# A change to a kernel

A Trainium2 kernel in Tile for eight cores. Each change is traced through the code before it is run; then its result is given, and at the end why.

## The inputs

From the reference program:

~~~python
kernel_name = 'mk_perceiver_d1_seqx_r2_feef65'
~~~

The reference program's inputs, by name, type and shape, before any split over the cores:

~~~text
x: bfloat16 [1, 256, 512]
ctx_1024: bfloat16 [1, 25088, 512]
L0_xattn_Wq_c: bfloat16 [512, 512]
L0_xattn_bq_c: bfloat16 [512]
L0_xattn_Wk_s: bfloat16 [512, 512]
L0_xattn_bk_s: bfloat16 [512]
L0_xattn_Wv_s: bfloat16 [512, 512]
L0_xattn_bv_s: bfloat16 [512]
L0_xattn_Wq_s: bfloat16 [512, 512]
L0_xattn_bq_s: bfloat16 [512]
L0_xattn_Wk_c: bfloat16 [512, 512]
L0_xattn_bk_c: bfloat16 [512]
L0_xattn_Wv_c: bfloat16 [512, 512]
L0_xattn_bv_c: bfloat16 [512]
L0_xattn_Wg: bfloat16 [512, 1024]
L0_xattn_bg: bfloat16 [512]
L0_attn_Wq: bfloat16 [512, 1024]
L0_attn_bq: bfloat16 [1024]
L0_attn_Wk: bfloat16 [512, 1024]
L0_attn_bk: bfloat16 [1024]
L0_attn_Wv: bfloat16 [512, 1024]
L0_attn_bv: bfloat16 [1024]
L0_attn_Wo: bfloat16 [1024, 512]
L0_ffn_gate_w: bfloat16 [512, 32]
L0_ffn_shared_gate_w: bfloat16 [512, 1024]
L0_ffn_shared_up_w: bfloat16 [512, 1024]
L0_ffn_shared_down_w: bfloat16 [1024, 512]
L0_ffn_routed_gate_w: bfloat16 [32, 512, 1024]
L0_ffn_routed_up_w: bfloat16 [32, 512, 1024]
L0_ffn_routed_down_w: bfloat16 [32, 1024, 512]
~~~

## The kernel

This version passes the check below.

~~~python
import numpy as np
import ml_dtypes
from contextlib import ExitStack
from concourse import mybir, bass
BF = mybir.dt.bfloat16
F32 = mybir.dt.float32
AF = mybir.ActivationFunctionType
ALU = mybir.AluOpType
AX = mybir.AxisListType
R8 = ("core_a", "core_b", "hbm")
GROUPS = [list(range(8))]
EPS = 1e-5
SC = 1.0 / float(np.sqrt(512.0))
def input_shard_spec():
    return {
        "ctx_1024": (None, R8, None),
        "L0_xattn_Wk_s": (None, R8),
        "L0_xattn_Wq_s": (None, R8),
        "L0_xattn_Wv_s": (R8, None),
        "L0_xattn_Wv_c": (R8, None),
        "L0_xattn_Wg": (R8, None),
        "L0_attn_Wq": (None, R8),
        "L0_attn_Wk": (None, R8),
        "L0_attn_Wv": (None, R8),
        "L0_attn_bq": (R8,),
        "L0_attn_bk": (R8,),
        "L0_attn_bv": (R8,),
        "L0_ffn_shared_gate_w": (None, R8),
        "L0_ffn_shared_up_w": (None, R8),
        "L0_ffn_shared_down_w": (R8, None),
        "L0_ffn_routed_gate_w": (R8, None, None),
        "L0_ffn_routed_up_w": (R8, None, None),
        "L0_ffn_routed_down_w": (R8, None, None),
    }
def _tables():
    p = np.arange(128)
    ident = np.eye(128)
    avg = np.full((128, 128), 1.0 / 512.0)
    neg = np.where(p[None, :] > p[:, None], -1e30, 0.0)
    upper = (p[:, None] < p[None, :]).astype(np.float64)
    ones = np.ones((128, 128))
    sel_o = (p[:, None] % 16 == np.arange(16)[None, :]).astype(np.float64)
    sel_f = np.concatenate(
        [(np.arange(32)[None, :] == 16 * a + p[:, None] % 16) for a in range(2)], 1
    ).astype(np.float64)
    pair = np.zeros((128, 32))
    pair[np.arange(64), np.arange(64) // 2] = 0.5
    irow = np.zeros((128, 32))
    irow[0] = 256.0 * (np.arange(32) - 64)
    tb = np.concatenate([avg, 0 * avg, neg, upper, ones, sel_o, sel_f, pair, irow], 1)
    s = np.arange(128)
    tf = np.zeros((8, 128, 160), np.float32)
    for r in range(8):
        tf[r, :, :128] = ((4 * r + s // 32) * 256 + s % 32 - 64 * 256)[None, :]
        tf[r, :, 128:] = (np.arange(32) - 64)[None, :]
    return ident.astype(ml_dtypes.bfloat16), tb.astype(ml_dtypes.bfloat16), tf
def kernel(tc, ins, outs):
    nc = tc.nc
    ident_np, tb_np, tf_np = _tables()
    ident_d = nc.inline_tensor(ident_np, name="c_ident")
    tb_d = nc.inline_tensor(tb_np, name="c_tb")
    tf_d = nc.inline_tensor(tf_np, name="c_tf")
    X = lambda n: ins["L0_xattn_" + n]
    A = lambda n: ins["L0_attn_" + n]
    Fw = lambda n: ins["L0_ffn_" + n]
    ctx_d = ins["ctx_1024"][0]
    x_d = ins["x"][0]
    es = ExitStack()
    sb = es.enter_context(tc.sbuf_pool(name="sb", bufs=1))
    ps = es.enter_context(tc.psum_pool(name="ps", bufs=1))
    ov = es.enter_context(tc.sbuf_pool(name="ov", bufs=1))
    BASE = {"1": 0, "2": 33280, "3": 33280 + 25600, "4": 33280 + 51200}
    LIM = {"1": 33280, "2": 25600, "3": 25600, "4": 16384}
    used = {}
    def T(shape, dt, name, reg=None):
        if reg is None:
            return sb.tile(shape, dt, name=name)
        size = int(np.prod(shape[1:])) * (4 if dt == F32 else 2)
        off = used.get(reg, 0)
        used[reg] = off + (size + 31) // 32 * 32
        assert used[reg] <= LIM[reg[0]], (reg, used[reg])
        return ov.tile(shape, dt, name=name, offset=BASE[reg[0]] + off)
    def acc(name, shape=(128, 512), dt=F32, tag="acc"):
        return ps.tile(list(shape), dt, name=name, tag=tag, bufs=2)
    def tpt(name, shape=(128, 1024), dt=BF):
        return ps.tile(list(shape), dt, name=name, tag="tp", bufs=2)
    def smt(name, shape, dt=F32):
        return ps.tile(list(shape), dt, name=name, tag="sm", bufs=2)
    chain = []
    def load(out, in_, throttle=0, after=None):
        i = nc.sync.dma_start(out=out, in_=in_)
        if after is not None:
            tc.add_manual_dep(
                i.ins,
                after.ins.name,
                mybir.DependencyInfo(mybir.DependencyClass.Sync, mybir.DependencyReason.DATA),
                reason="order",
            )
        if throttle and len(chain) >= throttle:
            tc.add_manual_dep(
                i.ins,
                chain[-throttle].ins.name,
                mybir.DependencyInfo(mybir.DependencyClass.Sync, mybir.DependencyReason.DATA),
                reason="throttle",
            )
        chain.append(i)
        return i
    def coll(o, i, stream, **kw):
        with tc.collective(replica_groups=GROUPS, shared_outs=[o], sems=1, stream=stream) as cc:
            inc = cc.remote_dma_broadcast_einops(o, i, remote_sem=cc.sems[0], **kw)
            cc.wait_inc(cc.sems[0], inc, acquire=[o])
    mm = nc.tensor.matmul
    V = nc.vector
    S = nc.scalar
    warm = T([128, 512], BF, "warm")
    V.memset(warm[:], 0.0)
    tiny = T([128, 1], F32, "tiny")
    epsc = T([128, 1], F32, "epsc")
    nc.gpsimd.memset(epsc[:], EPS)
    nc.scalar.preload_act_table_set("natural_log_exp_and_others")
    S.activation(out=tiny[:], in_=epsc[:], func=AF.Ln)
    es.enter_context(tc.manual_schedule(engines={mybir.EngineType.PE, mybir.EngineType.SP}))
    wps = smt("wps", (128, 512))
    for j in range(9):
        mm(wps[:], warm[:, 0:128], warm[:], start=True, stop=True)
    ident = T([128, 128], BF, "ident")
    x_sb = T([128, 2, 512], BF, "x_sb")
    wqc = T([128, 4, 512], BF, "wqc", "1")
    wkc = T([128, 4, 512], BF, "wkc", "1")
    ctxT = T([128, 4, 3136], BF, "ctxT", "1")
    ctx = T([128, 25, 512], BF, "ctx", "2")
    Ssb = T([128, 2, 3136], F32, "Ssb", "3")
    wks = T([128, 4, 64], BF, "wks")
    wqs = T([128, 4, 65], BF, "wqs")
    rows = T([4, 128], BF, "rows")
    rows2 = T([8, 128], BF, "rows2")
    brow = T([1, 3, 512], BF, "brow")
    tb = T([128, 784], BF, "tb")
    tf = T([128, 160], F32, "tf")
    x_own = T([32, 512], BF, "x_own")
    ctxr = T([64, 512], BF, "ctxr")
    wv = T([64, 2048], BF, "wv")
    load(x_sb[:], x_d.rearrange("(a p) h -> p a h", p=128))
    load(wks[:], X("Wk_s").rearrange("(k p) c -> p k c", p=128))
    load(ident[:], ident_d[:, :])
    load(wqc[:], X("Wq_c").rearrange("(k p) c -> p k c", p=128))
    def load_ctx(p, after=None, throttle=0):
        load(
            ctx[:, 2 * p:2 * p + 2, :],
            ctx_d[0:3072, :].rearrange("(p a) h -> p a h", p=128)[:, 2 * p:2 * p + 2, :],
            throttle, after,
        )
    load(rows[0:4, :], X("bq_c").rearrange("(k p) -> k p", p=128))
    load(ctxr[:], ctx_d.rearrange("(i n) h -> i n h", n=98)[:, 48:50, :])
    load_ctx(0)
    load_ctx(1)
    load(wqs[:, :, 0:64], X("Wq_s").rearrange("(k p) c -> p k c", p=128))
    for off, b, n in ((0, X("bq_s"), 4), (4, A("bq"), 1), (5, A("bk"), 1), (6, A("bv"), 1)):
        load(rows2[off:off + n, :], b.rearrange("(k p) -> k p", p=128))
    load(wkc[:], X("Wk_c").rearrange("(k p) c -> p k c", p=128))
    avg = tb[:, 0:128]
    neg = tb[:, 128:384]
    upper = tb[:, 384:512]
    ones = tb[:, 512:640]
    sel_o = tb[:, 640:656]
    sel_f = tb[:, 656:720].rearrange("p (a c) -> p a c", a=2)
    pair = tb[:, 720:752]
    irow = tb[0:1, 752:784]
    def rsqrt(t, n):
        S.activation(out=t, in_=t, func=AF.Ln, bias=epsc[0:n])
        return S.activation(out=t, in_=t, func=AF.Exp, scale=-0.5)
    kz = [T([128, 256], BF, "kz%d" % h) for h in range(2)]
    nc.gpsimd.memset(kz[0][64:128, :], 0.0)
    nc.gpsimd.memset(kz[1][0:64, :], 0.0)
    def ln_tok(out, in_, tag):
        st = T([128, 6], F32, "st" + tag)
        mv = T([128, 2], F32, "mv" + tag)
        V.bn_stats(out=st[:], in_=in_)
        V.bn_aggr(out=mv[:], in_=st[:])
        rs = T([128, 1], F32, "rs" + tag)
        S.activation(out=rs[:], in_=mv[:, 1:2], func=AF.Ln, bias=epsc[:])
        S.activation(out=rs[:], in_=rs[:], func=AF.Exp, scale=-0.5)
        V.tensor_scalar(out=out, in0=in_, scalar1=mv[:, 0:1], scalar2=rs[:], op0=ALU.subtract, op1=ALU.mult)
    def fold(wa, wb, tag):
        n = 64 if tag == "q" else 65
        pt = smt("fa" + tag, (128, 4, n))
        for h in range(4):
            for o in range(4):
                mm(pt[:, h, :], wa[:, o, 128 * h:128 * h + 128], wb[:, o, :], start=(o == 0), stop=(o == 3))
        w = T([128, 4, n], BF, "fw" + tag)
        if tag == "q":
            S.copy(out=w[:], in_=pt[:])
        else:
            V.tensor_copy(out=w[:], in_=pt[:])
        return w
    xn = T([128, 2, 512], BF, "xn")
    xnT = T([128, 4, 256], BF, "xnT")
    cols = T([128, 16], F32, "cols")
    colb = T([128, 16], BF, "colb")
    for a in range(2):
        ln_tok(xn[:, a, :], x_sb[:, a, :], "x%d" % a)
    fa = fold(wqc, wks, "q")
    for a in range(2):
        tp = tpt("tpx%d" % a, (128, 4, 128))
        for k in range(4):
            nc.tensor.transpose(tp[:, k, :], xn[:, a, 128 * k:128 * k + 128], ident[:])
        V.tensor_copy(out=xnT[:, :, 128 * a:128 * a + 128], in_=tp[:])
    tpb = smt("tpb", (128, 4), BF)
    nc.tensor.transpose(tpb[:], rows[:, :], ident[0:4, 0:4])
    V.tensor_copy(out=colb[:, 0:4], in_=tpb[:])
    mxc = T([128, 2, 7], F32, "mxc")
    lc = T([128, 2, 7], F32, "lc")
    nm = [T([128, 2], F32, "nm%d" % j) for j in range(2)]
    O = [acc("O%d" % a, tag="O") for a in range(2)]
    Pt = {}
    def perm(ap, k):
        return ap.rearrange("p (c k) -> p k c", k=4)[:, k]
    def width(c):
        return 512 if c < 6 else 64
    def do_T(p, eng):
        n2 = 2 if p < 12 else 1
        rowsn = 128 if p < 12 else 64
        tp = tpt("tpc%d" % p, (128, 2, 4, 128))
        for tt in range(n2):
            for k in range(4):
                nc.tensor.transpose(
                    tp[:, tt, k, 0:rowsn], perm(ctx[0:rowsn, 2 * p + tt, :], k), ident[0:rowsn, 0:rowsn]
                )
        if p < 12:
            o = ctxT[:, :, 256 * p:256 * p + 256].rearrange("p k (t c) -> p t k c", t=2)
            i = tp[:]
        else:
            o = ctxT[:, :, 3072:3136]
            i = tp[:, 0, :, 0:64]
        if eng == "a":
            S.copy(out=o, in_=i)
        else:
            V.tensor_copy(out=o, in_=i)
    def do_S(c, mid=()):
        w = width(c)
        for a in range(2):
            if a and mid:
                do_T(*mid)
            sp = acc("sc%d_%d" % (c, a))
            for k in range(4):
                mm(sp[:, 0:w], QT[:, k, 128 * a:128 * a + 128], ctxT[:, k, 512 * c:512 * c + w], start=(k == 0), stop=(k == 3))
            V.tensor_scalar(
                out=Ssb[:, a, 512 * c:512 * c + w], in0=sp[:, 0:w], scalar1=1.0, scalar2=-3e38,
                op0=ALU.mult, op1=ALU.max, accum_out=mxc[:, a, c:c + 1],
            )
    def do_max(j, c1):
        V.tensor_reduce(out=nm[j][:], in_=mxc[:, :, 0:c1], axis=AX.X, op=ALU.max)
        V.tensor_scalar(out=nm[j][:], in0=nm[j][:], scalar1=-SC, scalar2=None, op0=ALU.mult)
    def do_E(c, j):
        w = width(c)
        Pt[c] = sb.tile([128, 2, 512], BF, name="P%d" % c, tag="P", bufs=4)
        for a in range(2):
            S.activation(
                out=Pt[c][:, a, 0:w], in_=Ssb[:, a, 512 * c:512 * c + w], func=AF.Exp,
                bias=nm[j][:, a:a + 1], scale=SC, accum_out=lc[:, a, c:c + 1],
            )
    PTs = {}
    def do_P(c):
        nt = 4 if c < 6 else 1
        rowsn = min(128, width(c))
        tp = tpt("tpp%d" % c, (128, 4, 2, 128))
        for tt in range(nt):
            for a in range(2):
                nc.tensor.transpose(tp[0:rowsn, tt, a, :], Pt[c][:, a, 128 * tt:128 * tt + rowsn], ident[:])
        PT = sb.tile([128, 4, 256], BF, name="PT%d" % c, tag="PT", bufs=3)
        V.tensor_copy(
            out=PT[0:rowsn, 0:nt, :].rearrange("p t (a q) -> p t a q", a=2), in_=tp[0:rowsn, 0:nt]
        )
        PTs[c] = PT
    def do_V(c, start, stop):
        nt = 4 if c < 6 else 1
        rowsn = min(128, width(c))
        for a in range(2):
            for tt in range(nt):
                t = 4 * c + tt
                mm(O[a][:], PTs[c][0:rowsn, tt, 128 * a:128 * a + 128], ctx[0:rowsn, t, :], start=start and tt == 0, stop=stop and tt == nt - 1)
    do_T(0, "a")
    pb = smt("pbq", (64, 1))
    for o in range(4):
        mm(pb[:], wks[:, o, :], colb[:, o:o + 1], start=(o == 0), stop=(o == 3))
    bq = T([64, 1], F32, "bq")
    V.tensor_copy(out=bq[:], in_=pb[:])
    pq = smt("pq", (64, 256))
    for k in range(4):
        rhs = xnT[:, k, :].rearrange("p (s a t) -> p a s t", s=8, a=2)
        mm(pq[:], fa[:, k, :], rhs, start=(k == 0), stop=(k == 3))
    q_sl = T([64, 256], BF, "q_sl")
    qi = V.tensor_scalar(out=q_sl[:], in0=pq[:], scalar1=bq[:], scalar2=None, op0=ALU.add)
    QT = T([128, 4, 256], BF, "QT")
    coll(QT[:], q_sl[:], "q", repeat="R (j k) q -> S (R j) k q", sizes=dict(k=4, j=16))
    load_ctx(2, qi, 5)
    load_ctx(3, None, 5)
    for j, n in enumerate(["Wv_s", "Wv_c"]):
        load(wv[:, 512 * j:512 * j + 512], X(n)[:, :])
    load(wv[:, 1024:2048], X("Wg")[:, :])
    for p in range(4, 12):
        load_ctx(p, None, 5)
    load(ctx[0:64, 24, :], ctx_d[3072:3136, :])
    pid = nc.sync.partition_id()
    load(x_own[:], x_d[bass.ds(pid * 32, 32), :])
    load(tf[:], tf_d[bass.ds(pid, 1), :, :].rearrange("o p f -> (o p) f"))
    load(tb[:], tb_d[:, :])
    for j, n in enumerate(["bv_s", "bv_c", "bg"]):
        load(brow[:, j, :], X(n).rearrange("(o f) -> o f", o=1))
    awq = T([128, 4, 128], BF, "awq", "3b")
    awk = T([128, 4, 128], BF, "awk", "3b")
    awv = T([128, 4, 128], BF, "awv", "3b")
    gw = T([128, 4, 32], BF, "gw", "3b")
    wsg = T([128, 4, 128], BF, "wsg", "3b")
    wsu = T([128, 4, 128], BF, "wsu", "3b")
    wsd = T([128, 512], BF, "wsd", "3b")
    awo = T([128, 8, 512], BF, "awo", "3b")
    wg = [T([128, 4, 1024], BF, "wg%d" % e) for e in range(4)]
    wu = [T([128, 4, 1024], BF, "wu%d" % e, [None, "3b", "4b", "4b"][e]) for e in range(4)]
    wd = T([128, 4, 8, 512], BF, "wd", "1b")
    TH = 6
    GATES = [56, 19, 20]
    do_T(1, "v")
    crT = T([128, 4, 64], BF, "crT")
    tpr = smt("tpr", (128, 4, 64), BF)
    for k in range(4):
        nc.tensor.transpose(tpr[:, k, :], perm(ctxr[:, :], k), ident[0:64, 0:64])
    V.tensor_copy(out=crT[:], in_=tpr[:])
    tpb2 = smt("tpb2", (128, 8), BF)
    nc.tensor.transpose(tpb2[:, 0:7], rows2[0:7, :], ident[0:7, 0:7])
    V.tensor_copy(out=cols[:, 8:11], in_=tpb2[:, 4:7])
    V.tensor_copy(out=wqs[:, :, 64], in_=tpb2[:, 0:4])
    do_S(0)
    fb = fold(wkc, wqs, "k")
    do_T(2, "a")
    pk = smt("pk", (65, 256))
    for k in range(4):
        mm(pk[:], fb[:, k, :], xnT[:, k, :], start=(k == 0), stop=(k == 3))
    k_sl = T([64, 256], BF, "k_sl")
    beta = T([65, 256], BF, "beta")
    V.tensor_copy(out=k_sl[:], in_=pk[0:64])
    V.tensor_copy(out=beta[64:65, :], in_=pk[64:65])
    KT2 = T([128, 4, 256], BF, "KT2")
    coll(KT2[:], k_sl[:], "k", repeat="R (j k) q -> S (R j) k q", sizes=dict(k=4, j=16))
    do_T(3, "v")
    wvT = T([128, 1024], BF, "wvT")
    WT = T([128, 16, 512], BF, "WT", "4")
    tpw = smt("tpw", (128, 16, 64), BF)
    for j in range(16):
        nc.tensor.transpose(tpw[:, j, :], wv[:, 128 * j:128 * j + 128], ident[0:64, 0:64])
    V.tensor_copy(out=wvT[:], in_=tpw[:].rearrange("p j o -> p (j o)"))
    do_T(4, "a")
    do_S(1, (5, "v"))
    do_T(6, "a")
    for j in range(4):
        coll(
            WT[:, 4 * j:4 * j + 4, :], wvT[:, 256 * j:256 * j + 256].rearrange("p (j o) -> p j o", j=4),
            "w%d" % j, repeat="R p j o -> S p j (R o)",
        )
    late = []
    def later(out, in_):
        late.append((out, in_))
    def load_w(w, src, es_=range(4)):
        for e in es_:
            for k in range(4):
                for hf in range(2):
                    cs = slice(512 * hf, 512 * hf + 512)
                    later(w[e][:, k, cs], Fw(src)[e, 128 * k:128 * k + 128, cs])
    def issue(n, after=None):
        for j in range(n):
            load(late[0][0], late[0][1], TH, after if j == 0 else None)
            late.pop(0)
    load_w(wg, "routed_gate_w")
    load_w(wu, "routed_up_w", (0,))
    for t_, n in ((awq, "Wq"), (awk, "Wk"), (awv, "Wv")):
        later(t_[:], A(n).rearrange("(k p) c -> p k c", p=128))
    for j in range(4):
        later(awo[:, 2 * j:2 * j + 2, :], A("Wo").rearrange("(k p) c -> p k c", p=128)[:, 2 * j:2 * j + 2, :])
    later(gw[:], Fw("gate_w").rearrange("(k p) c -> p k c", p=128))
    later(wsg[:], Fw("shared_gate_w").rearrange("(k p) c -> p k c", p=128))
    later(wsu[:], Fw("shared_up_w").rearrange("(k p) c -> p k c", p=128))
    later(wsd[:], Fw("shared_down_w")[:, :])
    for e in range(4):
        for k in range(8):
            later(wd[:, e, k, :], Fw("routed_down_w")[e, 128 * k:128 * k + 128, :])
    load_w(wu, "routed_up_w", (1, 2, 3))
    issue(GATES[0])
    do_S(2, (7, "v"))
    do_max(0, 3)
    do_E(0, 0)
    do_T(8, "v")
    do_S(3, (9, "v"))
    do_E(1, 0)
    do_T(10, "v")
    do_S(4, (11, "v"))
    do_T(12, "v")
    do_E(2, 0)
    do_P(0)
    do_S(5)
    do_P(1)
    do_S(6)
    do_max(1, 7)
    dA = T([128, 2], F32, "dA")
    V.tensor_tensor(out=dA[:], in0=nm[1][:], in1=nm[0][:], op=ALU.subtract)
    S.activation(out=dA[:], in_=dA[:], func=AF.Exp)
    do_E(3, 1)
    do_V(0, True, False)
    vs = ExitStack()
    vs.enter_context(tc.manual_schedule(engines={mybir.EngineType.DVE, mybir.EngineType.Activation}))
    do_E(4, 1)
    do_P(2)
    do_V(1, False, False)
    do_V(2, False, True)
    do_E(5, 1)
    do_E(6, 1)
    OA = T([128, 2, 512], BF, "OA")
    V.tensor_scalar(out=OA[:, 0, :], in0=O[0][:], scalar1=dA[:, 0:1], scalar2=None, op0=ALU.mult)
    S.activation(out=OA[:, 1, :], in_=O[1][:], func=AF.Copy, scale=dA[:, 1:2])
    do_P(3)
    xoT = T([128, 4, 32], F32, "xoT")
    tpo = smt("tpo", (128, 4, 32), BF)
    for k in range(4):
        nc.tensor.transpose(tpo[:, k, :], x_own[:, 128 * k:128 * k + 128], ident[0:32, 0:32])
    V.tensor_copy(out=xoT[:], in_=tpo[:])
    ml = T([128, 9, 4], F32, "ml")
    mine = T([128, 4], F32, "mine")
    la = T([128, 2], F32, "la")
    V.tensor_reduce(out=la[:], in_=lc[:, :, 0:3], axis=AX.X, op=ALU.add)
    V.tensor_reduce(out=mine[:, 2:4], in_=lc[:, :, 3:7], axis=AX.X, op=ALU.add)
    V.tensor_copy(out=mine[:, 0:2], in_=nm[1][:])
    V.tensor_tensor(out=la[:], in0=la[:], in1=dA[:], op=ALU.mult)
    V.tensor_tensor(out=mine[:, 2:4], in0=mine[:, 2:4], in1=la[:], op=ALU.add)
    V.tensor_copy(out=ml[:, 8, :], in_=mine[:])
    coll(ml[:, 0:8, :], mine[:], "m", repeat="R p f -> S p R f")
    for a in range(2):
        mm(O[a][:], ident[:], OA[:, a, :], start=True, stop=False)
    do_P(4)
    do_V(3, False, False)
    s2 = smt("s2", (64, 256))
    for k in range(4):
        mm(s2[:], crT[:, k, :], KT2[:, k, :], start=(k == 0), stop=False)
    mm(s2[:], ones[64:65, 0:64], beta[64:65, :], start=False, stop=True)
    m2 = T([64, 1], F32, "m2")
    V.tensor_reduce(out=m2[:], in_=s2[:], axis=AX.X, op=ALU.max)
    V.tensor_scalar(out=m2[:], in0=m2[:], scalar1=-SC, scalar2=None, op0=ALU.mult)
    p2 = T([64, 256], BF, "p2")
    l2 = T([64, 1], F32, "l2")
    S.activation(out=p2[:], in_=s2[:], func=AF.Exp, bias=m2[:], scale=SC, accum_out=l2[:])
    V.reciprocal(out=l2[:], in_=l2[:])
    V.tensor_scalar(out=p2[:], in0=p2[:], scalar1=l2[:], scalar2=None, op0=ALU.mult)
    do_P(5)
    do_P(6)
    do_V(4, False, False)
    nM = T([128, 2], F32, "nM")
    V.tensor_reduce(out=nM[:], in_=ml[:, 0:8, 0:2].rearrange("p r f -> p f r"), axis=AX.X, op=ALU.min)
    fr = T([128, 9, 2], F32, "fr")
    V.tensor_tensor(out=fr[:], in0=nM[:].unsqueeze(1).to_broadcast([128, 9, 2]), in1=ml[:, :, 0:2], op=ALU.subtract)
    S.activation(out=fr[:], in_=fr[:], func=AF.Exp)
    lr = T([128, 8, 2], F32, "lr")
    V.tensor_tensor(out=lr[:], in0=fr[:, 0:8, :], in1=ml[:, 0:8, 2:4], op=ALU.mult)
    rl = T([128, 2], F32, "rl")
    V.tensor_reduce(out=rl[:], in_=lr[:].rearrange("p r f -> p f r"), axis=AX.X, op=ALU.add)
    V.reciprocal(out=rl[:], in_=rl[:])
    V.tensor_tensor(out=rl[:], in0=rl[:], in1=fr[:, 8, :], op=ALU.mult)
    do_V(6, False, False)
    pbar = smt("pbar", (128, 2, 32))
    for a in range(2):
        mm(pbar[:, a, :], p2[:, 128 * a:128 * a + 128], pair[0:64, :], start=True, stop=True)
    pbarb = T([128, 2, 32], BF, "pbarb")
    V.tensor_copy(out=pbarb[:], in_=pbar[:])
    px = smt("px", (128, 4, 32))
    for k in range(4):
        for a in range(2):
            mm(px[:, k, :], xn[:, a, 128 * k:128 * k + 128], pbarb[:, a, :], start=(a == 0), stop=(a == 1))
    pxb = T([128, 4, 32], BF, "pxb")
    V.tensor_copy(out=pxb[:], in_=px[:])
    do_V(5, False, True)
    Osend = OA
    V.tensor_scalar(out=Osend[:, 0, :], in0=O[0][:], scalar1=rl[:, 0:1], scalar2=None, op0=ALU.mult)
    oi = S.activation(out=Osend[:, 1, :], in_=O[1][:], func=AF.Copy, scale=rl[:, 1:2])
    Orecv = T([128, 2, 512], BF, "Orecv")
    for a in range(2):
        coll(Orecv[:, a, :], Osend[:, a, :], "o%d" % a, rearrange="R (S t) f -> S (R t) f", sizes=dict(t=16))
    issue(GATES[1], oi)
    junk = acc("junk", tag="O")
    def keep_warm(n):
        for _ in range(n):
            mm(junk[:], warm[:, 0:128], warm[:], start=True, stop=True)
    def wmm(out, j, ot, rhs, start, stop):
        mm(out[:, ot, :], WT[:, j, 128 * ot:128 * ot + 128], rhs, start=start, stop=stop)
    def bmm(out, b, ot, start, stop):
        mm(out[:, ot, :], brow[:, b, 128 * ot:128 * ot + 128], one32, start=start, stop=stop)
    one32 = ones[0:1, 0:32]
    sv = smt("sv", (128, 4, 32))
    for ot in range(4):
        for k in range(4):
            wmm(sv, 4 + k, ot, pxb[:, k, :], k == 0 and ot == 0, False)
        bmm(sv, 1, ot, False, ot == 3)
    s2c = T([128, 4, 32], F32, "s2c")
    s2cb = T([128, 4, 32], BF, "s2cb")
    V.tensor_copy(out=s2c[:], in_=sv[:])
    V.tensor_copy(out=s2cb[:], in_=sv[:])
    xbase = T([128, 4, 32], F32, "xbase")
    V.tensor_tensor(out=xbase[:], in0=s2c[:], in1=xoT[:], op=ALU.add)
    vs.close()
    cp = acc("cp", (128, 4, 32))
    for ot in range(4):
        bmm(cp, 0, ot, ot == 0, False)
    zp = acc("zp", (128, 4, 32))
    for ot in range(4):
        bmm(zp, 2, ot, ot == 0, False)
        for k in range(4):
            wmm(zp, 12 + k, ot, s2cb[:, k, :], False, False)
    op = smt("op", (128, 4, 2, 16))
    for a in range(2):
        for k in range(4):
            mm(op[:, k, a, :], Orecv[:, a, 128 * k:128 * k + 128], sel_o, start=(a == 0 and k == 0), stop=(a == 1 and k == 3))
    OT = T([128, 4, 32], BF, "OT")
    V.tensor_copy(out=OT[:], in_=op[:].rearrange("p k a t -> p k (a t)"))
    for ot in range(4):
        for k in range(4):
            wmm(cp, k, ot, OT[:, k, :], False, k == 3 and ot == 3)
    c2sb = T([128, 4, 32], BF, "c2sb")
    V.tensor_copy(out=c2sb[:], in_=cp[:])
    dlt = T([128, 4, 32], F32, "dlt")
    V.tensor_tensor(out=dlt[:], in0=cp[:], in1=s2c[:], op=ALU.subtract)
    for ot in range(4):
        for k in range(4):
            wmm(zp, 8 + k, ot, c2sb[:, k, :], False, k == 3 and ot == 3)
    th = T([128, 4, 32], F32, "th")
    S.activation(out=th[:], in_=zp[:], func=AF.Exp, scale=-1.0)
    S.activation(out=th[:], in_=th[:], func=AF.Ln, bias=1.0)
    S.activation(out=th[:], in_=th[:], func=AF.Exp, scale=-1.0)
    x1 = T([128, 4, 32], F32, "x1")
    V.tensor_tensor(out=x1[:], in0=th[:], in1=dlt[:], op=ALU.mult)
    V.tensor_tensor(out=x1[:], in0=x1[:], in1=xbase[:], op=ALU.add)
    last_exp = []
    lis = []
    def ln_T(src, tag):
        xs = T([128, 4, 2, 32], BF, "lx" + tag)
        V.tensor_copy(out=xs[:, :, 0, :], in_=src[:])
        S.activation(out=xs[:, :, 1, :], in_=src[:], func=AF.Square)
        lp = smt("lp" + tag, (128, 2, 32))
        keep_warm(4 if tag == "2" else 2)
        for k in range(4):
            mm(lp[:], avg, xs[:, k], start=(k == 0), stop=(k == 3))
        mean = T([128, 32], F32, "lm" + tag)
        V.tensor_copy(out=mean[:], in_=lp[:, 0, :])
        var = T([128, 32], F32, "lv" + tag)
        V.tensor_tensor(out=var[:], in0=mean[:], in1=mean[:], op=ALU.mult)
        V.tensor_tensor(out=var[:], in0=lp[:, 1, :], in1=var[:], op=ALU.subtract)
        V.tensor_scalar(out=var[:], in0=var[:], scalar1=0.0, scalar2=None, op0=ALU.max)
        last_exp.append(rsqrt(var[:], 128))
        xc = T([128, 4, 32], F32, "lc" + tag)
        bc = lambda t: t[:].unsqueeze(1).to_broadcast([128, 4, 32])
        V.tensor_tensor(out=xc[:], in0=src[:], in1=bc(mean), op=ALU.subtract)
        o = T([128, 4, 32], BF, "lo" + tag)
        li = V.tensor_tensor(out=o[:], in0=xc[:], in1=bc(var), op=ALU.mult)
        lis.append(li)
        g = T([128, 8, 4, 32], BF, "lg" + tag)
        coll(g[:].rearrange("p r k t -> p r (k t)"), o[:].rearrange("p k t -> p (k t)"), "n" + tag, repeat="R p f -> S p R f")
        return g
    X2 = ln_T(x1, "2")
    issue(GATES[2], lis[0])
    keep_warm(9)
    pak = acc("pak", (128, 256))
    for k in range(4):
        mm(pak[:], awk[:, k, :], X2[:, :, k, :], start=(k == 0), stop=(k == 3))
    paq = acc("paq", (128, 256))
    for k in range(4):
        mm(paq[:], awq[:, k, :], X2[:, :, k, :], start=(k == 0), stop=(k == 3))
    S.activation(out=kz[0][0:64, :], in_=pak[0:64], func=AF.Identity, bias=cols[0:64, 9:10])
    S.activation(out=kz[1][64:128, :], in_=pak[64:128], func=AF.Identity, bias=cols[64:128, 9:10])
    qT = T([128, 256], BF, "aq")
    V.tensor_scalar(out=qT[:], in0=paq[:], scalar1=cols[:, 8:9], scalar2=None, op0=ALU.add)
    vp = smt("vp", (128, 2, 128))
    def tok(out, X, k, rhs, start, stop):
        for r in range(4):
            mm(out[1](r), X[:, 4 * out[0] + r, k, :], rhs, start=start, stop=stop, tile_position=(0, 32 * r))
    for a in range(2):
        for k in range(4):
            tok((a, lambda r: vp[32 * r:32 * r + 32, a, :]), X2, k, awv[:, k, :], k == 0, k == 3)
    vb = T([128, 2, 128], BF, "vb")
    S.copy(out=vb[:], in_=vp[:])
    as0 = acc("as0", (128, 2, 128))
    as1 = acc("as1", (128, 2, 256))
    mm(as1[:], ident[:], neg.unsqueeze(1).to_broadcast([128, 2, 256]), start=True, stop=False)
    for h in range(2):
        mm(as0[:, h, :], qT[:, 0:128], kz[h][:, 0:128], start=(h == 0), stop=(h == 1))
    for h in range(2):
        mm(as1[:, h, :], qT[:, 128:256], kz[h][:], start=False, stop=(h == 1))
    am = T([128, 2, 2], F32, "am")
    al = T([128, 2, 2], F32, "al")
    ap0 = T([128, 2, 128], BF, "ap0", "2b")
    ap1 = T([128, 2, 256], BF, "ap1", "2b")
    apt = tpt("apt", (128, 2, 3, 128))
    keep_warm(7)
    apT = T([128, 2, 3, 128], BF, "apT", "2b")
    with tc.manual_schedule(engines={mybir.EngineType.DVE, mybir.EngineType.Activation}):
        for a, (sc, pr) in enumerate(((as0, ap0), (as1, ap1))):
            V.tensor_reduce(out=am[:, a, :], in_=sc[:], axis=AX.X, op=ALU.max)
            V.tensor_scalar(out=am[:, a, :], in0=am[:, a, :], scalar1=-0.125, scalar2=None, op0=ALU.mult)
            for h in range(2):
                S.activation(out=pr[:, h, :], in_=sc[:, h, :], func=AF.Exp, bias=am[:, a, h:h + 1], scale=0.125, accum_out=al[:, a, h:h + 1])
        for a, pr in enumerate((ap0, ap1)):
            V.reciprocal(out=al[:, a, :], in_=al[:, a, :])
            for h in range(2):
                V.tensor_scalar(out=pr[:, h, :], in0=pr[:, h, :], scalar1=al[:, a, h:h + 1], scalar2=None, op0=ALU.mult)
        for h in range(2):
            nc.tensor.transpose(apt[:, h, 0, :], ap0[:, h, :], ident[:])
        for h in range(2):
            for b in range(2):
                nc.tensor.transpose(apt[:, h, 1 + b, :], ap1[:, h, 128 * b:128 * b + 128], ident[:])
        V.tensor_copy(out=apT[:, 0], in_=apt[:, 0])
        V.tensor_copy(out=apT[:, 1], in_=apt[:, 1])
    ao = smt("ao", (128, 256))
    for h in range(2):
        lo = slice(64 * h, 64 * h + 64)
        mm(ao[lo, 0:128], vb[:, 0, lo], apT[:, h, 0, :], start=True, stop=True)
        mm(ao[lo, 128:256], vb[:, 0, lo], apT[:, h, 1, :], start=True, stop=False)
        mm(ao[lo, 128:256], vb[:, 1, lo], apT[:, h, 2, :], start=False, stop=True)
    aob = T([128, 256], BF, "aob")
    ai = V.tensor_scalar(out=aob[:], in0=ao[:], scalar1=cols[:, 10:11], scalar2=None, op0=ALU.add)
    aor = T([128, 8, 32], BF, "aor")
    coll(aor[:], aob[:], "a", rearrange="R p (S t) -> S p R t")
    issue(len(late), ai)
    keep_warm(4)
    yo = smt("yo", (128, 4, 32))
    for ot in range(4):
        for r in range(8):
            mm(yo[:, ot, :], awo[:, r, 128 * ot:128 * ot + 128], aor[:, r, :], start=(r == 0), stop=(r == 7))
    x2 = T([128, 4, 32], F32, "x2")
    V.tensor_tensor(out=x2[:], in0=yo[:], in1=x1[:], op=ALU.add)
    X3 = ln_T(x2, "3")
    pre = nc.scalar.preload_act_table_set("silu_and_others")
    tc.add_manual_dep(
        pre.ins, last_exp[-1].ins.name,
        mybir.DependencyInfo(mybir.DependencyClass.NoSync, mybir.DependencyReason.DATA), reason="order",
    )
    keep_warm(12)
    x2h = T([128, 4, 32], BF, "x2h")
    x2l = T([128, 4, 32], BF, "x2l")
    V.tensor_copy(out=x2h[:], in_=x2[:])
    V.tensor_tensor(out=x2l[:], in0=x2[:], in1=x2h[:], op=ALU.subtract)
    vs2 = ExitStack()
    vs2.enter_context(tc.manual_schedule(engines={mybir.EngineType.DVE, mybir.EngineType.Activation}))
    lg = smt("lg", (128, 2, 32))
    for a in range(2):
        for k in range(4):
            tok((a, lambda r: lg[32 * r:32 * r + 32, a, :]), X3, k, gw[:, k, :], k == 0, k == 3)
    X3t = T([128, 2, 512], BF, "X3t", "2b")
    tp3 = [acc("tp3%d" % a, (128, 4, 128)) for a in range(2)]
    for a in range(2):
        for k in range(4):
            tok((a, lambda r: tp3[a][32 * r:32 * r + 32, k, :]), X3, k, ident[:], True, True)
    sgu = smt("sgu", (128, 2, 256))
    for k in range(4):
        mm(sgu[:, 0, :], wsg[:, k, :], X3[:, :, k, :], start=(k == 0), stop=(k == 3))
    b32 = lambda t: t[:].unsqueeze(2).to_broadcast([128, 2, 32])
    iot = tf[:, 128:160].unsqueeze(1).to_broadcast([128, 2, 32])
    rmx = T([128, 2], F32, "rmx")
    V.tensor_reduce(out=rmx[:], in_=lg[:], axis=AX.X, op=ALU.max)
    score = T([128, 2], F32, "score")
    S.activation(out=score[:], in_=rmx[:], func=AF.Tanh, scale=0.5)
    e1 = T([128, 2, 32], F32, "e1")
    for a in range(2):
        V.scalar_tensor_tensor(out=e1[:, a, :], in0=lg[:, a, :], scalar=rmx[:, a:a + 1], in1=tf[:, 128:160], op0=ALU.is_equal, op1=ALU.mult)
    V.tensor_scalar(out=score[:], in0=score[:], scalar1=0.5, scalar2=0.5, op0=ALU.mult, op1=ALU.add)
    for a in range(2):
        S.activation(out=X3t[:, a, :], in_=tp3[a][:].rearrange("p k c -> p (k c)"), func=AF.Copy, scale=score[:, a:a + 1])
    rmn = T([128, 2], F32, "rmn")
    V.tensor_reduce(out=rmn[:], in_=e1[:], axis=AX.X, op=ALU.min)
    oh = T([128, 2, 32], BF, "oh")
    V.tensor_tensor(out=oh[:], in0=iot, in1=b32(rmn), op=ALU.is_equal)
    cm = smt("cm", (128, 3, 32))
    mm(cm[:, 0, :], ones[0:1, :], irow, start=True, stop=False)
    mm(cm[:, 1, :], ones[0:1, :], irow, start=False, stop=False)
    mm(cm[:, 0, :], upper, oh[:, 0, :], start=False, stop=False)
    mm(cm[:, 1, :], ones, oh[:, 0, :], start=False, stop=False)
    mm(cm[:, 1, :], upper, oh[:, 1, :], start=False, stop=True)
    cnt = smt("cnt", (128, 32))
    for a in range(2):
        mm(cnt[:], ones, oh[:, a, :], start=(a == 0), stop=(a == 1))
    for k in range(4):
        mm(sgu[:, 1, :], wsu[:, k, :], X3[:, :, k, :], start=(k == 0), stop=(k == 3))
    key = T([128, 2], F32, "key")
    for a in range(2):
        V.scalar_tensor_tensor(
            out=e1[:, a, :], in0=oh[:, a, :], scalar=1.0, in1=cm[:, a, :], op0=ALU.mult, op1=ALU.mult, accum_out=key[:, a:a + 1]
        )
    D01 = T([128, 2, 128], BF, "D01", "2b")
    for a in range(2):
        V.tensor_scalar(out=D01[:, a, :], in0=tf[:, 0:128], scalar1=key[:, a:a + 1], scalar2=None, op0=ALU.is_equal)
    cmax = T([128, 1], F32, "cmax")
    cint = T([128, 1], mybir.dt.int32, "cint")
    V.tensor_reduce(out=cmax[:], in_=cnt[:], axis=AX.X, op=ALU.max)
    V.tensor_copy(out=cint[:], in_=cmax[:])
    XG = T([128, 4, 128], BF, "XG", "2b")
    xgs = [acc("xg", (128, 4, 128), tag="O"), acc("xg2", (128, 4, 128))]
    for a in range(2):
        for k in range(4):
            mm(xgs[k // 2][:, k, :], X3t[:, a, 128 * k:128 * k + 128], D01[:, a, :], start=(a == 0 and k % 2 == 0), stop=(a == 1 and k % 2 == 1))
    V.tensor_copy(out=XG[:, 0], in_=xgs[0][:, 0])
    V.tensor_copy(out=XG[:, 1], in_=xgs[0][:, 1])
    S.copy(out=XG[:, 2:4], in_=xgs[1][:, 2:4])
    dt_p = tpt("dtp", (128, 256))
    for a in range(2):
        nc.tensor.transpose(dt_p[:, 128 * a:128 * a + 128], D01[:, a, :], ident[:])
    DT = T([128, 256], BF, "DT")
    V.tensor_copy(
        out=DT[:].rearrange("p (a s t) -> p s a t", s=8, a=2), in_=dt_p[:].rearrange("p (s a t) -> p s a t", s=8, a=2)
    )
    ssil = T([128, 256], F32, "ssil")
    S.activation(out=ssil[:], in_=sgu[:, 0, :], func=AF.Silu)
    sact = T([128, 256], BF, "sact")
    nat = lambda t: t.rearrange("p (s a t) -> p s a t", s=8, a=2)
    prm = lambda t: t[:].rearrange("p (a s t) -> p s a t", s=8, a=2)
    V.tensor_tensor(out=prm(sact), in0=nat(ssil[:]), in1=nat(sgu[:, 1, :]), op=ALU.mult)
    AT = T([128, 8, 128], BF, "AT", "2b")
    Gt, Ut = {}, {}
    def gu(pt, w, c0, c1):
        n = c1 - c0
        for k in range(4):
            for e in range(4):
                mm(pt[32 * e:32 * e + 32, 0:n], XG[:, k, 32 * e:32 * e + 32], w[e][:, k, c0:c1], start=(k == 0), stop=(k == 3), tile_position=(0, 32 * e))
    act = T([128, 1024], BF, "act", "2b")
    sil = T([128, 1024], BF, "sil", "2b")
    def act_mul(U, c0, c1):
        V.tensor_tensor(out=act[:, c0:c1], in0=sil[:, c0:c1], in1=U[:, 0:c1 - c0], op=ALU.mult)
    def act_T(c0, c1, eng):
        n = (c1 - c0) // 128
        tp = tpt("tpa%d" % c0, (128, n, 128))
        for j in range(n):
            nc.tensor.transpose(tp[:, j, :], act[:, c0 + 128 * j:c0 + 128 * j + 128], ident[:])
        o = AT[:, c0 // 128:c1 // 128, :]
        if eng == "a":
            S.copy(out=o, in_=tp[:])
        else:
            V.tensor_copy(out=o, in_=tp[:])
    fin = [smt("fin%d" % hh, (64, 256)) for hh in range(2)]
    ENG = (mybir.EngineType.PE, mybir.EngineType.Activation, mybir.EngineType.DVE)
    rv = nc.values_load(cint[0:1, 0:1], engines=ENG, min_val=0, max_val=256)
    G0 = acc("G0")
    gu(G0, wg, 0, 512)
    S.activation(out=sil[:, 0:512], in_=G0[:], func=AF.Silu)
    U0 = acc("U0", tag="O")
    gu(U0, wu, 0, 512)
    act_mul(U0, 0, 512)
    G1 = acc("G1")
    gu(G1, wg, 512, 1024)
    S.activation(out=sil[:, 512:1024], in_=G1[:], func=AF.Silu)
    act_T(0, 512, "v")
    U1a = acc("U1a", tag="O")
    gu(U1a, wu, 512, 768)
    act_mul(U1a, 512, 768)
    U1b = acc("U1b", tag="O")
    gu(U1b, wu, 768, 1024)
    act_mul(U1b, 768, 1024)
    Y = [acc("Y%d" % h, (128, 256)) for h in range(2)]
    def down(h, its):
        for it in its:
            for e in range(4):
                mm(Y[h][32 * e:32 * e + 32, :], AT[:, it, 32 * e:32 * e + 32], wd[:, e, it, 256 * h:256 * h + 256], start=(it == 0), stop=(it == 7), tile_position=(0, 32 * e))
    for src, first in ((x2h, True), (x2l, False)):
        for hh in range(2):
            for q in range(2):
                mm(fin[hh][32 * hh:32 * hh + 32, 128 * q:128 * q + 128], src[:, 2 * hh + q, :], ident[:], start=first and q == 0, stop=False, tile_position=(0, 32 * hh))
    down(0, range(4))
    act_T(512, 768, "a")
    down(1, range(4))
    act_T(768, 1024, "v")
    down(0, range(4, 6))
    down(1, range(4, 6))
    down(0, range(6, 8))
    down(1, range(6, 8))
    Yb = T([128, 512], BF, "Yb")
    S.copy(out=Yb[:, 0:256], in_=Y[0][:])
    V.tensor_copy(out=Yb[:, 256:512], in_=Y[1][:])
    FS = T([128, 2, 2, 256], BF, "FS", "2b")
    fps = [[acc("fp%d%d" % (h, a), (128, 256), tag=("O" if h == 0 else "tp")) for a in range(2)] for h in range(2)]
    for h in range(2):
        cs = slice(256 * h, 256 * h + 256)
        for a in range(2):
            mm(fps[h][a][:], sact[:, 128 * a:128 * a + 128], wsd[:, cs], start=True, stop=False)
    for h in range(2):
        cs = slice(256 * h, 256 * h + 256)
        for a in range(2):
            mm(fps[h][a][:], DT[:, 128 * a:128 * a + 128], Yb[:, cs], start=False, stop=True)
    for h in range(2):
        S.copy(out=FS[:, h, 0], in_=fps[h][0][:])
        V.tensor_copy(out=FS[:, h, 1], in_=fps[h][1][:])
    pick = lambda t, a: t[:, 128 * a:128 * a + 128]
    def more(j):
        with tc.If(rv > 32 * j):
            for a in range(2):
                V.tensor_scalar(out=key[:, a:a + 1], in0=key[:, a:a + 1], scalar1=-32.0, scalar2=None, op0=ALU.add)
                V.tensor_scalar(out=D01[:, a, :], in0=tf[:, 0:128], scalar1=key[:, a:a + 1], scalar2=None, op0=ALU.is_equal)
            xp = acc("xg_%d" % j, (128, 4, 128))
            for k in range(4):
                for a in range(2):
                    mm(xp[:, k, :], X3t[:, a, 128 * k:128 * k + 128], D01[:, a, :], start=(a == 0), stop=(a == 1))
            V.tensor_copy(out=XG[:], in_=xp[:])
            dp = tpt("dtp_%d" % j, (128, 256))
            for a in range(2):
                nc.tensor.transpose(pick(dp, a), D01[:, a, :], ident[:])
            V.tensor_copy(
                out=DT[:].rearrange("p (a s t) -> p s a t", s=8, a=2), in_=dp[:].rearrange("p (s a t) -> p s a t", s=8, a=2)
            )
            for i2 in range(2):
                G = acc("G_%d_%d" % (j, i2))
                U = acc("U_%d_%d" % (j, i2), tag="O")
                cs = slice(512 * i2, 512 * i2 + 512)
                gu(G, wg, 512 * i2, 512 * i2 + 512)
                gu(U, wu, 512 * i2, 512 * i2 + 512)
                S.activation(out=sil[:, cs], in_=G[:], func=AF.Silu)
                V.tensor_tensor(out=act[:, cs], in0=sil[:, cs], in1=U[:], op=ALU.mult)
                tp = tpt("tpa_%d_%d" % (j, i2), (128, 4, 128))
                for q in range(4):
                    nc.tensor.transpose(tp[:, q, :], act[:, 512 * i2 + 128 * q:512 * i2 + 128 * q + 128], ident[:])
                V.tensor_copy(out=AT[:, 4 * i2:4 * i2 + 4, :], in_=tp[:])
            Yx = acc("Y_%d" % j, tag="O")
            for it in range(8):
                for e in range(4):
                    mm(Yx[32 * e:32 * e + 32, :], AT[:, it, 32 * e:32 * e + 32], wd[:, e, it, :], start=(it == 0), stop=(it == 7), tile_position=(0, 32 * e))
            V.tensor_copy(out=Yb[:], in_=Yx[:])
            for a in range(2):
                fx = acc("fp_%d_%d" % (j, a))
                mm(fx[:], pick(DT, a), Yb[:], start=True, stop=True)
                V.tensor_tensor(out=FS[:, :, a, :], in0=FS[:, :, a, :], in1=fx[:].rearrange("p (h f) -> p h f", h=2), op=ALU.add)
            if j < 7:
                more(j + 1)
    more(1)
    vs2.close()
    fall = T([64, 8, 256], BF, "fall", "2b")
    FR = T([128, 2, 512], BF, "FR", "2b")
    for h in range(2):
        coll(FR[:, h, :], FS[:, h].rearrange("p a h -> p (a h)"), "f%d" % h, rearrange="R (S t) f -> S (R t) f", sizes=dict(t=16))
    finb = T([64, 256], BF, "finb")
    for h in range(2):
        ph = slice(32 * h, 32 * h + 32)
        for a in range(2):
            mm(fin[h][ph, :], sel_f[:, a, :], FR[:, h, 256 * a:256 * a + 256], start=False, stop=(a == 1), tile_position=(0, 32 * h))
        if h == 0:
            S.copy(out=finb[ph], in_=fin[h][ph, :])
        else:
            V.tensor_copy(out=finb[ph], in_=fin[h][ph, :])
        coll(fall[ph], finb[ph], "z%d" % h, repeat="R p f -> S p R f")
    ov = outs[0][0].rearrange("(r t) (q f) -> q t r f", t=32, q=2)
    for q in range(2):
        nc.sync.dma_start(out=ov[q], in_=fall[32 * q:32 * q + 32])
    es.close()
~~~

## The check

Each version is built for the chip and then run in the instruction-level simulator with its race detector on. The run must end, and the outputs must be finite and agree with the reference within bounds. A version can fail by a data race, a semaphore race, a deadlock, NaN or inf, wrong values, a read of memory that it has not written, or a refusal by the build. The simulator fills memory that was never written with NaN and refuses most reads of bytes that still belong to an earlier tile. Tile gives a tile its slot at its first write; tiles of one tag take their slots in the order in which the code first writes them, while other ready work may be reordered; a deadlock over slots is found when the kernel is built.

## Change 1, to the kernel above

~~~diff
--- before.py
+++ after.py
@@ -637,11 +637,19 @@
         pre.ins, last_exp[-1].ins.name,
         mybir.DependencyInfo(mybir.DependencyClass.NoSync, mybir.DependencyReason.DATA), reason="order",
     )
-    keep_warm(12)
+    keep_warm(7)
     x2h = T([128, 4, 32], BF, "x2h")
     x2l = T([128, 4, 32], BF, "x2l")
     V.tensor_copy(out=x2h[:], in_=x2[:])
     V.tensor_tensor(out=x2l[:], in0=x2[:], in1=x2h[:], op=ALU.subtract)
+    x2p = tpt("x2p", (64, 256), F32)
+    for src, first in ((x2h, True), (x2l, False)):
+        for hh in range(2):
+            for q in range(2):
+                mm(x2p[32 * hh:32 * hh + 32, 128 * q:128 * q + 128], src[:, 2 * hh + q, :], ident[:], start=first and q == 0, stop=not first and q == 1, tile_position=(0, 32 * hh))
+    keep_warm(4)
+    x2n = T([64, 256], F32, "x2n", "2b")
+    S.copy(out=x2n[:], in_=x2p[:])
     vs2 = ExitStack()
     vs2.enter_context(tc.manual_schedule(engines={mybir.EngineType.DVE, mybir.EngineType.Activation}))
     lg = smt("lg", (128, 2, 32))
@@ -677,10 +685,9 @@
     mm(cm[:, 1, :], ones[0:1, :], irow, start=False, stop=False)
     mm(cm[:, 0, :], upper, oh[:, 0, :], start=False, stop=False)
     mm(cm[:, 1, :], ones, oh[:, 0, :], start=False, stop=False)
-    mm(cm[:, 1, :], upper, oh[:, 1, :], start=False, stop=True)
-    cnt = smt("cnt", (128, 32))
-    for a in range(2):
-        mm(cnt[:], ones, oh[:, a, :], start=(a == 0), stop=(a == 1))
+    mm(cm[:, 1, :], upper, oh[:, 1, :], start=False, stop=False)
+    for a in range(2):
+        mm(cm[:, 2, :], ones, oh[:, a, :], start=False, stop=(a == 1))
     for k in range(4):
         mm(sgu[:, 1, :], wsu[:, k, :], X3[:, :, k, :], start=(k == 0), stop=(k == 3))
     key = T([128, 2], F32, "key")
@@ -693,7 +700,7 @@
         V.tensor_scalar(out=D01[:, a, :], in0=tf[:, 0:128], scalar1=key[:, a:a + 1], scalar2=None, op0=ALU.is_equal)
     cmax = T([128, 1], F32, "cmax")
     cint = T([128, 1], mybir.dt.int32, "cint")
-    V.tensor_reduce(out=cmax[:], in_=cnt[:], axis=AX.X, op=ALU.max)
+    V.tensor_reduce(out=cmax[:], in_=cm[:, 2, :], axis=AX.X, op=ALU.max)
     V.tensor_copy(out=cint[:], in_=cmax[:])
     XG = T([128, 4, 128], BF, "XG", "2b")
     xgs = [acc("xg", (128, 4, 128), tag="O"), acc("xg2", (128, 4, 128))]
@@ -737,7 +744,6 @@
             S.copy(out=o, in_=tp[:])
         else:
             V.tensor_copy(out=o, in_=tp[:])
-    fin = [smt("fin%d" % hh, (64, 256)) for hh in range(2)]
     ENG = (mybir.EngineType.PE, mybir.EngineType.Activation, mybir.EngineType.DVE)
     rv = nc.values_load(cint[0:1, 0:1], engines=ENG, min_val=0, max_val=256)
     G0 = acc("G0")
@@ -761,10 +767,6 @@
         for it in its:
             for e in range(4):
                 mm(Y[h][32 * e:32 * e + 32, :], AT[:, it, 32 * e:32 * e + 32], wd[:, e, it, 256 * h:256 * h + 256], start=(it == 0), stop=(it == 7), tile_position=(0, 32 * e))
-    for src, first in ((x2h, True), (x2l, False)):
-        for hh in range(2):
-            for q in range(2):
-                mm(fin[hh][32 * hh:32 * hh + 32, 128 * q:128 * q + 128], src[:, 2 * hh + q, :], ident[:], start=first and q == 0, stop=False, tile_position=(0, 32 * hh))
     down(0, range(4))
     act_T(512, 768, "a")
     down(1, range(4))
@@ -836,14 +838,15 @@
     for h in range(2):
         coll(FR[:, h, :], FS[:, h].rearrange("p a h -> p (a h)"), "f%d" % h, rearrange="R (S t) f -> S (R t) f", sizes=dict(t=16))
     finb = T([64, 256], BF, "finb")
+    junk2 = acc("junk2")
+    for _ in range(8):
+        mm(junk2[:, 0:256], warm[:, 0:128], warm[:, 0:256], start=True, stop=True)
     for h in range(2):
         ph = slice(32 * h, 32 * h + 32)
+        fin = smt("fin%d" % h, (64, 256))
         for a in range(2):
-            mm(fin[h][ph, :], sel_f[:, a, :], FR[:, h, 256 * a:256 * a + 256], start=False, stop=(a == 1), tile_position=(0, 32 * h))
-        if h == 0:
-            S.copy(out=finb[ph], in_=fin[h][ph, :])
-        else:
-            V.tensor_copy(out=finb[ph], in_=fin[h][ph, :])
+            mm(fin[ph, :], sel_f[:, a, :], FR[:, h, 256 * a:256 * a + 256], start=(a == 0), stop=(a == 1), tile_position=(0, 32 * h))
+        V.tensor_tensor(out=finb[ph], in0=fin[ph, :], in1=x2n[ph], op=ALU.add)
         coll(fall[ph], finb[ph], "z%d" % h, repeat="R p f -> S p R f")
     ov = outs[0][0].rearrange("(r t) (q f) -> q t r f", t=32, q=2)
     for q in range(2):
~~~

### Trace

**Step 1. Hunks in order.**
- `keep_warm(12)` becomes `keep_warm(7)`, with `keep_warm(4)` later; both write `junk` (tag "O").
- New `x2p`, tag "tp", (64,256) F32, gets eight matmuls from `x2h`/`x2l`. New `x2n`, (64,256) F32 SBUF in region "2b", gets an `S.copy`.
- `cnt` (tag "sm") goes; its two matmuls now write `cm[:, 2, :]`, and the stop flag moves there.
- `cmax` reads `cm[:, 2, :]`.
- The early `fin` list and its eight matmuls are removed.
- At the end: `junk2` (tag "acc") with eight matmuls; `fin0`/`fin1` are allocated in the loop; both halves of `finb` come from a DVE add with `x2n`.

**Step 2. x2p values and written-bits.** Do the two halves in one bank clear each other?
- First source, hh=0: q=0 has start=True and writes partitions 0-31, columns 0-127. q=1 has start=False, columns 128-255. hh=1 does the same on partitions 32-63.
- The Trainium skill's PSUM page says a starting matmul clears the 2 KiB bank only on the 32-partition quadrants it writes. With M=32, hh=1's start clears quadrant 1 and leaves quadrant 0.
- Within a quadrant, q=1 finds its bits clear and overwrites, whatever the slot held before.
- Second source: start=False for all four, so `x2l` adds to `x2h`. Last trip hh=1, q=1 has stop=True.
- Operands: `src[:, 2*hh+q, :]` is [128,32], `ident` is [128,128], output [32,128], and the tile column 32*hh equals the output's start partition. All are legal.
- The two column tiles sharing a bank lie in one row tile (row 0), so the row-tile collision does not arise.

**Step 3. Layout.** `x2p[32*hh+t, 128*q+c]` holds feature 256*hh+128*q+c of token t. The later `FR[:, h, ...]` half h covers features 256*h to 256*h+255. They agree, so the residual lands where `fin` used to seed it.

**Step 4. Bytes of x2n.** Does "2b" still fit, and does anything overwrite `x2n` before the end?
- In code order: ap0 512, ap1 1024, apT 1536 (3072); x2n 1024 (4096); X3t 2048 (6144); D01 512 (6656); XG 1024 (7680); AT 2048 (9728); act 2048, sil 2048 (13824); FS 2048 (15872); fall 4096 (19968); FR 2048 (22016).
- The limit is 25600, so 3584 bytes remain.
- `x2n` owns offsets 3072-4095 and no other "2b" tile touches them. `ctx` in region "2" covers the same bytes, but its last read is `do_V(5, False, True)`, well before; Tile orders overlapping tiles by their releases, so the copy waits on it.
- Only partitions 0-63 exist and all are written by the copy, before both reads of `x2n[ph]`.

**Step 5. Tag "tp".** Does `x2p` starve `dtp`?
- Two slots. `apt` takes one and is released by the apT copies. `x2p` takes the other, `dtp` the next free one, `tpa0` after that, then `tpa512`, `tpa768` and the two `fps` of h=1.
- `x2p` is released by `S.copy(out=x2n[:], in_=x2p[:])`, which depends only on PE matmuls whose inputs are `x2h` and `x2l` from DVE. Those casts need only `x2`, and precede `vs2`.
- PE keeps code order: the x2p matmuls wait for DVE, and DVE waits for nothing later on PE. No cycle forms.
- The ACT copy may run on either side of the silu table preload; the skill's ScalarE page lists copy as filler in every set.

**Step 6. cm.** Is `cm[:, 2, :]` seeded correctly?
- `cm` is (128,3,32), so index 2 is in range, and columns 64-95 of it had no other writer.
- The only start is `mm(cm[:, 0, :], ones[0:1, :], irow, start=True, ...)`, with M=128: all four quadrants of the bank are cleared.
- No intervening matmul writes columns 64-95. Trip a=0 finds clear bits and overwrites; trip a=1 adds. The result is the count, replicated on all partitions.
- Columns 0-63 keep their sums: nothing starts again in this bank. `cm[:, 1, :]` loses its own stop, and the skill says that flag has no observable effect on hardware; the bank's last matmul, on `cm[:, 2, :]`, still has one.

**Step 7. cm readers.** `key` and `cmax` on DVE follow all the cm matmuls in code, and Tile adds waits per bank. No PE write enters that bank after a=1 until a later tile. `cmax` reads [128,32] F32 from PSUM into [128,1]; `cint` is unchanged downstream.

**Step 8. Tag "sm".** Do removing `cnt` and moving `fin` alter slots harmfully?
- Order is now yo, lp3, lg, sgu, cm, fin0, fin1. `lg` is last read by the e1 operations before oh and cm, so cm can replace it; sgu holds the other slot until sact.
- `fin0` and `fin1` come after both cm and sgu have been read. `more` uses only "acc", "O" and "tp", so no sm tile sits inside the If.

**Step 9. Final loop.**
- h=0: two matmuls, a=0 start=True clears quadrant 0, a=1 adds; output partitions 0-31, 256 columns. h=1: partitions 32-63, own tile and bank.
- Each `fin` now starts afresh, so the removed seed leaves no stale dependence; its value returns through `x2n`.
- `V.tensor_tensor(out=finb[ph], in0=fin[ph, :], in1=x2n[ph], ...)` has one PSUM and one SBUF input, both starting at 32*h. The skill's limit of one PSUM tensor input is kept, and the two-SBUF-input hang cannot apply.
- `finb[ph]` is fully written before `coll(fall[ph], ...)`.

**Step 10. junk2 and the If blocks.** `junk2` takes an "acc" slot after the last Y or the nested `fp_j_a` tiles. It reads only `warm`, is never read itself, and nothing later uses "acc". How releases inside a skipped If are counted is not printed; Tile documents such blocks as discrete units, and the FS read after `more(1)` already crosses the same boundary. `keep_warm` 7 plus 4 only rewrites `junk`, whose last use still precedes `xg` in "O".

**Step 11. Weighing.** No fault was reached. The riskiest new access is the shared-bank accumulation in `x2p` together with the unstarted `cm[:, 2, :]`; the first is closed by `start=first and q == 0` acting per quadrant, the second by the full-width start on `cm[:, 0, :]`. The remaining doubt is new PSUM tiles allocated after the If. The forecast is a pass.

Verdict before the run: it passes the check (chance of passing: 89 in 100).

### Result

The version passed the check.

## Why change 1 passed

A near version deadlocked:

~~~text
concourse.bass_interp.DeadlockException: Deadlock detected!
Tile fp01_1584 (needed by I-1588, InstMatmult from kernel.py::786) is waiting for a slot of tag 'O' of pool 'ps' (bufs=2); all of that tag's slots are held by fp00_1583, junk_877.
If the tiles on a line above must be live at the same time, raise bufs= for their tag or give some of them another tag.
Core 0, ins I-1589, InstMatmult from kernel.py::786 deadlocked waiting for instruction I-1588, InstMatmult from kernel.py::786 to start in instruction I-1589
Core 0, ins I-1590, InstMatmult from kernel.py::786 deadlocked waiting for instruction I-1589, InstMatmult from kernel.py::786 to start in instruction I-1590
[cut]
~~~

From that version to this one:

~~~diff
--- before.py
+++ after.py
@@ -839,5 +839,7 @@
         coll(FR[:, h, :], FS[:, h].rearrange("p a h -> p (a h)"), "f%d" % h, rearrange="R (S t) f -> S (R t) f", sizes=dict(t=16))
     finb = T([64, 256], BF, "finb")
-    keep_warm(8)
+    junk2 = acc("junk2")
+    for _ in range(8):
+        mm(junk2[:, 0:256], warm[:, 0:128], warm[:, 0:256], start=True, stop=True)
     for h in range(2):
         ph = slice(32 * h, 32 * h + 32)
~~~

The easiest place to break was the tag "O", which has `bufs=2`. `junk` is an "O" tile that `keep_warm` writes, so its slot is freed only after the last `keep_warm` in the code. Here that is the `keep_warm(4)` before `x2n`, ahead of `xg`. The final warm-up writes `junk2 = acc("junk2")`, an "acc" tile that nothing later competes with. `xg`, `U0`, `U1a` and `U1b` then pass through, and `fp00` and `fp01` can hold both "O" slots together.

They must: the first loop writes `sact` products into all four `fps` tiles before any `DT` matmul, and the `FS` copies that release them come after those.

The near version ended with `keep_warm(8)`, which kept `junk` alive past `fps`. One slot was left for the rest, enough for tiles taken in turn but not for a pair. The message says so: `fp01_1584` waits for tag 'O', held by `fp00_1583` and `junk_877`. PE follows a manual schedule, so I-1589 waits behind I-1588; `fp00`'s completing matmul and the last `junk` matmuls are later on PE. The rule comes from the code and the message. The build found it, so no program reached a chip.

The `cm` and `x2p` accumulations rest on starts clearing bits per bank and quadrant, from the Trainium skill's PSUM page.

The trace in hindsight. The forecast was right. Step 10 decided it with "whose last use still precedes `xg` in "O"", the condition the near version broke, though it did not count that `fp00` and `fp01` need both slots. Recounted, step 4's 22016 of 25600 bytes leaves 3584, and the eight removed `fin` matmuls match the eight for `x2p`. Step 10 left open how releases in a skipped If are counted; the pass settles that the "acc" tile after `more(1)` builds and runs under the check, not how the releases work. The chip itself was not run.

To carry over. When a warm-up or scratch PSUM tile gets a new use late in the code, find its last use and count the tiles of its tag that must be live together in between against `bufs`.
